# A change to a kernel

A Trainium2 kernel in raw Bass. Each change is traced through the code before it is run; then its result is given, and at the end why.

## The inputs

From the reference program:

~~~python
kernel_name = 'mk_hybrid_d1_jaxref_r8_972ff3'
~~~

The reference program's inputs, by name, type and shape:

~~~text
L0_attn_a_query: float32 [4, 512, 128]
L0_attn_a_W_qkv: float32 [384, 128]
L0_attn_a_b_qkv: float32 [384]
L0_attn_a_W_out: float32 [128, 128]
L0_attn_a_b_out: float32 [128]
L0_attn_a_weight_q: float32 [16, 3, 8]
L0_attn_a_weight_v: float32 [16, 3, 8]
L0_attn_b_Wq: float32 [128, 128]
L0_attn_b_bq: float32 [128]
L0_attn_b_Wk: float32 [128, 128]
L0_attn_b_bk: float32 [128]
L0_attn_b_Wv: float32 [128, 128]
L0_attn_b_bv: float32 [128]
L0_attn_b_Wo: float32 [128, 128]
L0_attn_b_bo: float32 [128]
L0_attn_b_Ws: float32 [16, 128]
L0_attn_b_bs: float32 [16]
L0_ffn_Wg: float32 [128, 8]
L0_ffn_W1: float32 [8, 128, 256]
L0_ffn_W2: float32 [8, 256, 128]
~~~

## The kernel

This version passes the check below. Parts that the changes do not touch are left out, as marked.

~~~python
from contextlib import ExitStack
import concourse.bass as bass
from concourse import mybir
F32 = mybir.dt.float32
F16 = mybir.dt.float16
BF16 = mybir.dt.bfloat16
ALU = mybir.AluOpType
ACT = mybir.ActivationFunctionType
AX_X = mybir.AxisListType.X
P = 128
B, L, D = 4, 512, 128
T = L // P
H, DH = 16, 8
GROUPS, HG = 4, 4
# ... lines 15 to 39 left out
UNITS = HG * T + HG + HG // 2
# ... lines 41 to 46 left out
NG = B * GROUPS
# ... lines 48 to 56 left out
def key_range(t):
    return max(t - 1, 0), min(t + 1, T - 1) + 1
def q_order():
    local = [divmod(w, T) for w in range(GLOBAL_W)]
    order = {w: (GPAIR * n, T + 1) for n, w in enumerate((2, 5))} | {w: (i, T) for i, w in enumerate((8, 11, 14, 17))}
    return [order[w] if w in order else local.pop(0) for w in range(UNITS_Q)]
def q_unit(g, w):
    if g >= 2:
        return Q_ORDER[w]
    if w < GLOBAL_W:
        return divmod(w, T)
    if w < TOP_W:
        return GPAIR * (w - GLOBAL_W), T + 1
    return w - TOP_W, T
Q_ORDER = q_order()
def scored(u):
    if u < UNITS:
        return UNITS_Q + FIRST_LEAD + (u + 1) * (UNITS_Q + LEAD - FIRST_LEAD) // UNITS
    return min(NG * UNITS_Q, UNITS_Q + LEAD + (u + 1) * UNITS_Q // UNITS)
def scored_beside(g, u):
    return range(scored(g * UNITS + u - 1), scored(g * UNITS + u))
def row_unit(u):
    return min(u // HG, T + 1), u - HG * min(u // HG, T + 1)
def row_of(unit):
    g, u = divmod(unit, UNITS)
    return g * ROWS + min(u // HG, T + 1)
NORM_AT, KV_AT, AGAIN_AT = 9, 13, 20
KV_ONE = 2
PAIR = 2
ROWS_SEL = PAIR * SLOT
MORE_ROUNDS = {(g, u) for g in range(1, 5) for u in range(0, UNITS, 2)} | {(5, u) for u in (0, 2, 4)}
A_PERIOD = 3
LANE_BEFORE = {2: 0, 3: 2}
GATE_SPREAD = ((0, 1, 2, 3, 4, 5),)
IN_RING, Y_RING = 8, 4
READ = 4
ROW_W = D + 16
UNUSED = 4096
class Wave:
    def __init__(self, tag, first, count):
        self.tag, self.first, self.count = tag, first, count
        self.jt = count * T
        self.nt = (2 * self.jt * P + E * (P - 1)) // P
        self.region = self.jt * P
        self.slots = E * self.region + P
    def holds(self, b):
        return self.first <= b < self.first + self.count
    def row_tiles(self, b):
        return slice((b - self.first) * T, (b - self.first + 1) * T)
EARLY = Wave("early", 2, 2)
LATE = Wave("late", 0, 3)
PAIRS = EARLY.first * E
NT_EARLY, NT = EARLY.nt, LATE.nt
WAVE = LATE.count
DENSE = (B - WAVE) * E
GATE_ONE = {1: (0, 1), 2: (2, 3), 3: (4, 5)}
ROUTE_PAIR, SLOTS_PAIR = {7: 2, 10: 3}, {7: 2, 10: 3}
TABLE_PAIR = {11: (0, 1), 12: (2,)}
C_PAIR = 8
ZERO_PAIR = {2: (1, 0), 3: (1, 1), 4: (1, 2), 5: (1, 3), 6: (0, 0), 7: (0, 1), 8: (0, 2), 9: (0, 3)}
C_TILE, SCORES_TILE, QKV_TILE, QK_TILE, VALUE_TILE = 2, 3, 7, {5: 0, 6: 1}, 4
ROUNDS_TILE = {i: 2 if i < 12 else 3 for i in range(4, NT_EARLY - 1)}
ROWS_TILE, STORE_TILE = 7, 12
C_AT = {(0, 11): ("turn", 2), (0, 16): ("turn", 3), (0, 18): ("score",),
        (1, 6): ("qkv", 2, 0), (1, 17): ("qkv", 2, 1), (2, 6): ("qkv", 2, 2), (2, 17): ("qkv", 2, 3),
        (3, 6): ("qkv", 3, 0), (3, 17): ("qkv", 3, 1), (4, 6): ("qkv", 3, 2), (6, 7): ("qkv", 3, 3)}
NORMS_C = {(0, 4): 2, (0, 7): 3}
BIAS_C = {3: 2, 7: 3}
TILES_AHEAD = (3, 2, 3, 3)
TILES_BESIDE = (5, 5, 5, 5, 0, 0, 0, 0)
SUM_AT = {6: (0, 1), 7: (2,)}
GATE_PARTS = 6
TAILS = {(4, 16): (0, 0), (5, 16): (0, 1), (6, 16): (0, 2), (7, 16): (0, 3),
         (8, 16): (1, 0), (9, 16): (1, 1), (10, 16): (1, 2), (11, 16): (1, 3),
         (12, 16): (2, 0), (12, 18): (2, 1), (13, 7): (2, 2), (13, 16): (2, 3)}
NORMS = {(6, 6): 0, (10, 6): 1, (13, 5): 2}
EXPS = {(7, 18): 0, (11, 18): 1, (13, 18): 2}
GATES = {(7, 19): (0, 0), (7, 21): (0, 1), (8, 1): (0, 2), (8, 3): (0, 3), (8, 5): (0, 4), (8, 6): (0, 5),
         (11, 19): (1, 0), (11, 21): (1, 1), (12, 1): (1, 2), (12, 3): (1, 3), (12, 5): (1, 4), (12, 6): (1, 5),
         (13, 19): (2, 0), (13, 21): (2, 1), (14, 1): (2, 2), (14, 3): (2, 3), (14, 5): (2, 4), (14, 6): (2, 5)}
# ... lines 137 to 144 stand in the diff
    for a in range(2, B):
        step = n + 1 - A_PERIOD * (a - 2)
        if (a, step) != (2, 0) and 0 <= step < 7:
            yield step, a
def shared_bank_uses():
    order = [("qk", 0), ("qk", 1), ("kv", 0), ("again", 0)]
    for g in range(NG):
        at = {NORM_AT: ("norm", g - 1)} if g else {KV_ONE: ("kv", 1)}
        if g + 2 < NG:
            at[qk_at(g)], at[KV_AT] = ("qk", g + 2), ("kv", g + 2)
        if g + 1 < NG:
            at[AGAIN_AT] = ("again", g + 1)
        if g == SEL_GROUP:
            at[SEL_AT] = ("sel",)
        for u in range(UNITS):
            if (g, u) in TAILS:
                at[u] = ("tail", *TAILS[g, u])
            if (g, u) in ROUTES:
                at[u] = ("route", ROUTES[g, u])
            if (g, u) in C_AT:
                at[u] = C_AT[g, u]
        order += [at[u] for u in sorted(at)]
    order += [("norm", NG - 1)] + [("tail", B - 1, k) for k in range(4)]
    uses = {}
    for u in order:
        uses[u] = len(uses)
    return uses
def tiles_ahead(k):
    first = sum(TILES_AHEAD[:k])
    return range(first, first + TILES_AHEAD[k])
def tiles_beside(m, half):
    first = sum(TILES_AHEAD) + sum(TILES_BESIDE[:m])
    middle, last = first + (TILES_BESIDE[m] + 1) // 2, first + TILES_BESIDE[m]
    return range(first, middle) if half == 0 else range(middle, last)
def down_bank(m):
    return 2 if m < DENSE // 2 or m % 2 == 0 else 3
def slot_count(w, slot):
    return len(range(slot, w.nt, Y_RING))
def build(nc, x, w_qv, w_out, haar, haar_inv, chan, rows, w_gate, w1, w2, w_qkv, w_s, w_o,
          ident, band_q, band_k, tri, iota, tie, kshift, out):
    ctx = ExitStack()
    with ctx:
        def sb(name, shape, dt=F32):
            return ctx.enter_context(nc.sbuf_tensor(name, shape, dt))
        def sem(name):
            return ctx.enter_context(nc.semaphore(name))
        WQV = sb("WQV", [P, 2 * D])
        WOUT = sb("WOUT", [P, D])
        HAAR = sb("HAAR", [P, P])
        HINV = sb("HINV", [P, P])
        CHAN = sb("CHAN", [P, 10])
        BS = sb("BS", [P, 2])
        PLACE = sb("PLACE", [P, B * H])
        ROW = sb("ROW", [P, 5 * D])
        WG = sb("WG", [P, E])
        W12 = sb("W12", [P, E + 1, HID + HALVES * D])
        W1 = W12[:, 0:E, 0:HID]
        W2 = W12[:, 0:E, HID:].rearrange("p e (h d) -> p e h d", h=HALVES)
        WQKV = sb("WQKV", [P, 3 * D])
        WS = sb("WS", [P, SLOT + H])
        WO = sb("WO", [P, D])
        IDENT = sb("IDENT", [P, P])
        BANDQ = sb("BANDQ", [P, 3 * P])
        BANDK = sb("BANDK", [P, 2, P], BF16)
        POS = sb("POS", [P, T, P])
        BANDK32, TRI32 = (POS[:, 2 * n:2 * n + 2, :].rearrange("p t s -> p (t s)") for n in range(2))
        SUM2 = sb("SUM2", [P, T * HG, DH])
        IOTA32 = SUM2[:, :, :].rearrange("p n d -> p (n d)")
        IDB = sb("IDB", [P, P], BF16)
        IDH = sb("IDH", [P, P], F16)
        TRI = sb("TRI", [P, 2, P], BF16)
        IOTA = sb("IOTA", [P, P], BF16)
        TIE = sb("TIE", [P, E, E])
        KSH = sb("KSH", [P, 3])
        WPROD = sb("WPROD", [P, 3])
        BQV = sb("BQV", [P, 2])
        HALF = sb("HALF", [P, T])
        ZERO = sb("ZERO", [P, 1])
        MEAN_C = sb("MEAN_C", [P, 2, T])
        X = sb("X", [P, B * T, D])
# ... lines 225 to 332 left out
        names = """x0_in haar_in first_in x1_in x_in rest_in bias_ready consts_ready
# ... lines 334 to 338 left out
            misc_full misc_free p2_done exp_done pv_done out_s att_done
            route x_sum
            t_xb t_mv t_rstd t_xn t_exp t_comb stored dve_step pool_step""".split()
        S = {n: sem(n) for n in names}
        F = [{n: sem(f"ffn{f}_{n}") for n in ("up", "relu", "square", "square_act", "down", "acc")}
             for f in range(2)]
        R = {w.tag: {n: sem(f"{w.tag}_{n}") for n in
                     """twice mask idx table zeroed scattered tile_id tile_t tile_xt tile_up tile_relu tile_sq tile_down tile_y
                     tile_in0 tile_in1 tile_in2 tile_in3 tile_in4 tile_in5 tile_in6 tile_in7
                     y_out0 y_out1 y_out2 y_out3""".split() + [f"y_in{b}" for b in range(w.count)]}
             for w in (EARLY, LATE)}
# ... lines 350 to 399 left out
        def _(sp):
# ... lines 401 to 478 left out
            spread(1)
            for g in range(NG):
                if g % GROUPS == GROUPS - 1 and g // GROUPS + 1 < B:
                    store_rows(g // GROUPS + 1)
                if g >= 2:
                    sp.wait_ge(S["misc_free"], free("qk", g) + 1)
                    spread(g)
                sp.wait_ge(S["misc_free"], free("kv", g) + 1)
                spread_top(g)
            sp.wait_ge(R["late"]["table"], 1)
            sp.wait_ge(R["late"]["scattered"], 16 * 2 * LATE.jt)
            sp.wait_ge(S["stack"], B)
            sp.wait_ge(S["stack_v"], B)
            sp.wait_ge(S["p2_done"], (NG - 2) * UNITS)
            for n in range(NT):
                if n % READ == 0:
                    read = tile_numbers(LATE, n)
                if n == HG:
                    sp.wait_ge(S["p2_done"], (NG - 1) * UNITS)
                tile_load(LATE, n, read[n % READ])
            def store(b):
                sp.dma_start(out[:, seq(b), :], X[:, seq(b), :]).then_inc(S["stored"], 16)
            sp.wait_ge(S["p2_done"], NG * UNITS)
            results(LATE)
            for b in range(WAVE):
                sp.wait_ge(S["x_sum"], EARLY.count + b + 1)
                store(b)
            sp.wait_ge(F[1]["acc"], DENSE)
            store(B - 1)
            sp.wait_ge(S["stored"], 16 * B)
        @block.gpsimd
        def _(pool):
            steps = Steps(pool, S["pool_step"])
            link = steps.link
            def rstd(n, b):
                m = stat_set(n, b)
                pool.wait_ge(S[n + "_mv"], b + 1)
                link(nc.gpsimd.tensor_scalar(VE[m][:, :], MV[m][:, :, 1], LN_EPS, None, ALU.add))
                power = nc.gpsimd.tensor_tensor(RSTD[m][:, :], VE[m][:, :], HALF[:, :], ALU.pow)
                if n == "c" and b >= EARLY.first:
                    mean = MEAN_C[:, b - EARLY.first, :]
                    link(power)
                    link(nc.gpsimd.tensor_scalar(mean, MV[m][:, :, 0], -1.0, None, ALU.mult))
                    nc.gpsimd.tensor_tensor(mean, mean, RSTD[m][:, :], ALU.mult).then_inc(S["c_rstd"], 1)
                else:
                    power.then_inc(S[n + "_rstd"], 1)
            def with_bias(b, row):
                bias = ROW[:, row * D:(row + 1) * D].unsqueeze(1).to_broadcast([P, T, D])
                return nc.gpsimd.tensor_tensor(XB[b % 2][:, :, :], X[:, seq(b), :], bias, ALU.add)
            def stacks(b):
                qst, kst = QST[b % 2], KST[b % 2]
                q, k = heads(QKV[:, seq(b), 0:D]), heads(QKV[:, seq(b), D:2 * D])
                if b >= 2:
                    pool.wait_ge(S["misc_full"], full("again", (b - 1) * GROUPS - 1))
                    nc.gpsimd.memset(qst[:, :, :, SHIFT:SHIFT + 3], 0.0)
                pool.wait_ge(S["stack_hi"], b + 1)
                nc.gpsimd.tensor_tensor(qst[:, :, :, 2 * DH:3 * DH], q, qst[:, :, :, 0:DH], ALU.subtract)
                nc.gpsimd.tensor_tensor(kst[:, :, :, DH:2 * DH], k, kst[:, :, :, 0:DH], ALU.subtract).then_inc(S["stack"], 1)
            def key_rows(b):
                pool.wait_ge(S["stack"], b + 1)
                pool.wait_ge(S["value_hi"], b + 1)
                kst = KST[b % 2][:].rearrange("p t h c -> p (t h c)").bitcast(F32).rearrange("p (n c) -> p n c", c=K_W)
                nc.gpsimd.tensor_copy(KV[:, :, :, 0:K_W].rearrange("p t h c -> p (t h) c"), kst).then_inc(S["kv_ready"], 1)
            def qkv_bias(b, g):
                pool.wait_ge(S["misc_free"], free("qkv", b, T - 1) + 1)
                x = QKV[:, seq(b), :]
                pool.wait_ge(S["att_done"], g)
                link(nc.gpsimd.tensor_tensor(VG[64:128, b, :], VG[64:128, b, :], ROW[64:128, 3 * D:4 * D], ALU.add))
                nc.gpsimd.tensor_tensor(x, x, ROW[:, D:4 * D].unsqueeze(1).to_broadcast([P, T, 3 * D]), ALU.add).then_inc(S["c_bias"], 1)
            def global_values(b):
                vgz = VGZ[b % 2]
                even = QKV[0:64, b * T, 2 * D:3 * D].rearrange("p (m two d) -> p m two d", two=2, d=DH)[:, :, 0, :]
                odd = VG[64:128, b, :].rearrange("p (m two d) -> p m two d", two=2, d=DH)[:, :, 1, :]
                pair = vgz[:, :, :].rearrange("p (m two) c -> p m two c", two=2)
                link(nc.gpsimd.tensor_copy(pair[0:64, :, 0, 2 * PART:2 * PART + DH], even))
                nc.gpsimd.tensor_copy(pair[64:128, :, 1, 2 * PART:2 * PART + DH], odd).then_inc(S["stack_v"], 1)
                pool.wait_ge(S["stack_v"], b + 1)
            def gather(g):
                if g % GROUPS == 0:
                    pool.wait_ge(S["kv_stored"], 16 * (g // GROUPS + 1))
# ... lines 559 to 564 stand in the diff
                        bounds_check=L * H - 1, oob_is_err=False).then_inc(GOT_IN[g % 2], 16)
            def gathered(g):
                pool.wait_ge(GOT_IN[g % 2], got_done(g))
                if g >= 3:
                    pool.wait_ge(S["pv_done"], (g - 3) * ROWS + T + 1)
                if g >= 2:
                    pool.wait_ge(S["misc_full"], full("kv", g - 2))
                nc.gpsimd.tensor_copy(VSEL[g % 3][:, :, PART:PART + DH], GOT[g % 2][:, :, K_W:K_W + DH])
                nc.gpsimd.tensor_copy(GOT_K[g % 2][:, :, :], GOT[g % 2][:, :, 0:K_W]).then_inc(S["got_k"], 1)
            def attended(g):
                pool.wait_ge(S["misc_free"], free("norm", g) + 1)
                link(nc.gpsimd.tensor_tensor(SUM2[:, :, :], NRM[:, :, 0, :], NRM[:, :, 1, :], ALU.add))
                c = g % GROUPS * HG * DH
                o = AT[:, :, c:c + HG * DH].rearrange("p t (i d) -> p t i d", i=HG)
                two = SUM2[:, :, :].rearrange("p (t i) d -> p t i d", t=T)
                third = NRM[:, :, 2, :].rearrange("p (t i) d -> p t i d", t=T)
                nc.gpsimd.tensor_tensor(o, two, third, ALU.add).then_inc(S["att_done"], 1)
            def scatter(w, b, n):
                j, k = w.row_tiles(b).start + n // 2, n % 2
                if n == 0:
                    pool.wait_ge(R[w.tag]["zeroed"], 16)
                    pool.wait_ge(R[w.tag]["idx"], b - w.first + 1)
                    pool.wait_ge(R[w.tag]["twice"], b - w.first + 1)
# ... lines 588 to 593 stand in the diff
                if w is EARLY:
                    pool.wait_ge(R[w.tag]["tile_id"], n + 1)
                i = n if w is EARLY else slot
                nc.gpsimd.indirect_dma_start(
                    YT[w.tag][:, :], bass.IndirectOffsetOnAxis(ap=IDY[w.tag][:, i:i + 1], axis=0), YST[w.tag][slot], None,
                    bounds_check=2 * w.jt * P - 1, oob_is_err=False).then_inc(Y_OUT[w.tag][slot], 16)
            nc.gpsimd.memset(ZERO[:, :], 0.0).then_inc(S["zero_ready"], 1)
            link(nc.gpsimd.memset(HALF[:, :], -0.5))
            rstd("a", 0)
            rstd("a", 1)
            pool.wait_ge(S["x0_in"], 16)
            pool.wait_ge(S["x1_in"], 16)
            pool.wait_ge(S["first_in"], 16 * 8)
            pool.wait_ge(S["a_xn"], 2)
            for b in range(2):
                with_bias(b, 0).then_inc(S["a_xb"], 1)
            rstd("a", 2)
            rstd("g", 0)
            rstd("g", 1)
            pool.wait_ge(S["rest_in"], REST)
            nc.gpsimd.tensor_copy(BANDK[:, :, :], BANDK32[:, :].rearrange("p (s i) -> p s i", s=2))
            nc.gpsimd.tensor_copy(TRI[:, :, :], TRI32[:, :].rearrange("p (s i) -> p s i", s=2))
            nc.gpsimd.tensor_copy(IOTA[:, :], IOTA32[:, :])
            nc.gpsimd.tensor_copy(IDB[:, :], IDENT[:, :])
            nc.gpsimd.tensor_copy(IDH[:, :], IDENT[:, :]).then_inc(S["consts_ready"], 1)
            pool.wait_ge(S["consts_ready"], 1)
            pool.wait_ge(S["x_in"], 16 * (B - 2))
            for b in range(2, B):
                pool.wait_ge(S["a_x1"], b - 1)
                with_bias(b, 0).then_inc(S["a_xb"], 1)
                if b == 2:
                    rstd("a", 3)
            rstd("g", 2)
            pool.wait_ge(S["act_zero2"], 1)
            for vsel in VSEL:
                nc.gpsimd.memset(vsel[:, :, PART + DH:PART + DH + 1], 1.0)
            for v32, vgz in zip(V32, VGZ):
                nc.gpsimd.memset(v32[:, :, :, DH:DH + 1], 1.0)
                pair = vgz[:, :, :].rearrange("p (m two) c -> p m two c", two=2)
                link(nc.gpsimd.memset(pair[0:64, :, 0, 2 * PART + DH:3 * PART], 1.0))
                link(nc.gpsimd.memset(pair[64:128, :, 1, 2 * PART + DH:3 * PART], 1.0))
            rstd("g", 3)
            for b in range(2, B):
                for n in range(2 * T):
                    scatter(EARLY, b, n)
                    if (b, n) == (2, T - 1):
                        rstd("c", 0)
            stacks(0)
            rstd("c", 1)
            for n in range(NT_EARLY):
                tile_out(EARLY, n)
                if n == ROWS_TILE:
                    key_rows(0)
            for slot in range(Y_RING):
                pool.wait_ge(Y_OUT["early"][slot], 16 * slot_count(EARLY, slot))
# ... lines 649 to 664 stand in the diff
                        rstd("t", a)
                if g % GROUPS == 2 and b and b + 1 < B:
# ... lines 667 to 672 stand in the diff
                    qkv_bias(BIAS_C[g], g)
                if g % GROUPS == 0 and b + 1 < B:
                    stacks(b + 1)
                    key_rows(b + 1)
# ... lines 677 to 687 stand in the diff
                if n == tiles_ahead(1)[-1]:
                    rstd("t", B - 1)
        @block.scalar
        def _(act):
            def a_step(s, a):
                hxt, qs, _, cs = CHAIN[a == 1]
                bank = CHAIN_BANK[a == 1]
                if s == 0:
                    act.wait_ge(S["a_haar"], a + 1)
                    nc.scalar.copy(hxt[:, :], bank[0][:, :]).then_inc(S["a_haar_s"], 1)
                elif s == 1:
                    act.wait_ge(S["a_qv"], 2 * a + 1)
                    src = bank[1][:, :].rearrange("p (t c) -> p t c", t=T)
                    dst = qs[:, :].rearrange("p (t c) -> p t c", t=T)
                    for lo, hi, w in BANDS:
                        if w is None:
                            nc.scalar.copy(dst[:, :, lo:hi], src[:, :, lo:hi]).then_inc(S["a_q_s"], 1)
                        else:
                            nc.scalar.activation(dst[:, :, lo:hi], src[:, :, lo:hi], ACT.Identity, scale=WPROD[:, w:w + 1],
                                                 bias=BQV[:, 0:1] if w == 0 else 0.0)
                elif s == 2:
                    act.wait_ge(S["a_coef"], a + 1)
                    nc.scalar.copy(cs[:, :], bank[0][:, :]).then_inc(S["a_coef_s"], 1)
                elif s == 5:
                    act.wait_ge(S["g_t"], a + 1)
                    nc.scalar.copy(XNT_ALL[:, cols(a)], BANK[7][:, :]).then_inc(S["g_t_s"], 1)
                    if EARLY.holds(a):
                        j = EARLY.row_tiles(a)
                        nc.scalar.copy(XROW["early"][:, 1, j, 0:D], XROW["early"][:, 0, j, 0:D]).then_inc(R["early"]["twice"], 1)
                elif s == 6:
                    act.wait_ge(S["g_sub"], a + 1)
                    nc.scalar.activation(GE[:, :, :], GL[:, :, :], ACT.Exp).then_inc(S["g_exp"], 1)
            def c_turned(c):
                if c >= EARLY.first:
                    act.wait_ge(S["misc_full"], full("turn", c))
                    nc.scalar.copy(XNT_ALL[:, cols(c)], MISC[:, :]).then_inc(S["misc_free"], 1)
                else:
                    act.wait_ge(S["c_t"], c + 1)
                    nc.scalar.copy(XNT_ALL[:, cols(c)], turn_bank(c)[:, :]).then_inc(S["c_t_s"], 1)
            def scores_out(w):
                if w:
                    act.wait_ge(S["misc_full"], full("score"))
                    act.wait_ge(S["sel_t"], w)
                else:
                    act.wait_ge(S["sel_score"], 1)
                nc.scalar.activation(SC[0:ROWS_SEL, 0:LH], MISC[0:ROWS_SEL, 0:LH], ACT.Identity,
                                     bias=BS[0:ROWS_SEL, 0:1]).then_inc(S["misc_free" if w else "sel_score_s"], 1)
            def tail(b, k):
                if k == 0:
                    act.wait_ge(S["misc_full"], full("tail", b, 0))
                    nc.scalar.activation(ATT[:, :], MISC[:, :], ACT.Copy, scale=1.0 / 3.0).then_inc(S["misc_free"], 1)
                elif k == 2:
                    act.wait_ge(S["misc_full"], full("tail", b, 2))
                    nc.scalar.copy(XNT_ALL[:, cols(b)], MISC[:, :]).then_inc(S["misc_free"], 1)
                    if b < WAVE:
                        j = slice(b * T, (b + 1) * T)
                        nc.scalar.copy(XROW["late"][:, 1, j, 0:D], XROW["late"][:, 0, j, 0:D]).then_inc(R["late"]["twice"], 1)
            def t_exp(b):
                act.wait_ge(S["misc_free"], free("tail", b, 3) + 1)
                nc.scalar.activation(GE[:, :, :], GL[:, :, :], ACT.Exp).then_inc(S["t_exp"], 1)
            def hidden(s, n):
                for hh in range(HALVES):
                    u = n * HALVES + hh
                    act.wait_ge(s["up"], u + 1)
                    if n >= 2:
                        act.wait_ge(s["square_act" if hh else "square"], n - 1)
                    nc.scalar.activation(RELU[u % 4][:, :], UP_BANK[hh][:, :], ACT.Relu).then_inc(s["relu"], 1)
                if n >= 2:
                    act.wait_ge(s["down"], n - 1)
                act.wait_ge(s["relu"], u)
                nc.scalar.activation(HID_T[n % 2][0][:, :], RELU[(u - 1) % 4][:, :], ACT.Square).then_inc(s["square"], 1)
                act.wait_ge(s["relu"], u + 1)
                nc.scalar.activation(HID_T[n % 2][1][:, :], RELU[u % 4][:, :], ACT.Square).then_inc(s["square_act"], 1)
            def zero(dst):
                n = dst.shape[1]
                return nc.scalar.copy(dst, ZERO[:, 0:1].to_broadcast([P, n]))
            def zero_keys(n, i):
                last = zero(KZ[n][i].bitcast(F32))
                if i == HG - 1:
                    last.then_inc(S["heads_zero"], 1)
# ... lines 768 to 895 left out
            def probability(g, u):
                r, n = row_unit(u)
                u += g * UNITS
                act.wait_ge(S["p2_done"], u + 1)
# ... lines 900 to 911 left out
            for g in range(NG):
                b = g // GROUPS + 1
                for u in range(UNITS):
                    probability(g, u)
                    if g + 2 < NG:
# ... lines 917 to 941 left out
                    if u == AGAIN_AT and g + 1 < NG:
                        transposed_again(g + 1)
            outputs(NG - 1)
# ... lines 945 to 964 left out
        def _(dve):
# ... lines 966 to 1225 left out
            def maxima(units):
                for v in units:
# ... lines 1228 to 1318 left out
            for g in range(NG):
                for u in range(UNITS):
# ... lines 1321 to 1339 left out
                    if (g, u) == (SEL_GROUP, SEL_AT + 1):
# ... lines 1341 to 1348 left out
                    if u == KV_AT + 1 and g + 2 < NG:
# ... lines 1350 to 1354 left out
            divide(NG - 1)
# ... lines 1356 to 1386 left out
        def _(pe):
# ... lines 1388 to 1564 left out
            def p2(g, r, n):
                u = g * UNITS + r * HG + n
# ... lines 1567 to 1584 left out
                last.then_inc(S["p2_done"], 1)
            def pv(g, r):
                count = HG // 2 if r == T + 1 else HG
                u = g * UNITS + r * HG
# ... lines 1589 to 1624 left out
            def turn_orders(bank):
                for n, rows_n in enumerate((BEST, TSEB)):
# ... lines 1627 to 1727 left out
            for g in range(NG):
                for u in range(UNITS):
# ... lines 1730 to 1739 left out
                    if u == qk_at(g) and g + 2 < NG:
# ... lines 1741 to 1750 left out
                    if (g, u) == (SEL_GROUP, SEL_AT):
# ... lines 1752 to 1761 left out
                    if u == KV_AT and g + 2 < NG:
# ... lines 1763 to 1765 left out
                    if u == AGAIN_AT and g + 1 < NG:
                        transpose_again(g + 1)
            pv(NG - 1, T + 1)
            tile_turn(LATE, 0)
            tile_up(LATE, 0)
            norm(NG - 1)
# ... lines 1772 to 1824 left out
    for level, first in ((3, 0), (3, 16), (2, 32), (1, 64)):
# ... lines 1826 to 1859 left out
~~~

## The check

Each version is built for the chip and then run in the instruction-level simulator with its race detector on. The run must end, and the outputs must be finite and agree with the reference within bounds. A version can fail by a data race, a semaphore race, a deadlock, NaN or inf, wrong values, a read of memory that it has not written, or a refusal by the build. The simulator fills memory that was never written with NaN and refuses most reads of bytes that still belong to an earlier tile.

## Change 1, to the kernel above

~~~diff
--- before.py
+++ after.py
@@ -137,8 +137,10 @@
 ROUTES = {(8, 7): 0, (12, 7): 1, (14, 6): 2}
 SLOTS_AT = {(8, 8): 0, (12, 8): 1, (14, 7): 2}
 TABLE_STEPS = {(14, 11): 0, (14, 14): 1, (14, 17): 2}
-SCATTERS = {9: (0, range(0, 4)), 10: (0, range(4, 8)), 13: (1, range(0, 8)), 14: (2, range(0, 8))}
+SCATTERS = {9: (0, 0, (11, 14, 17, 20)), 10: (0, 4, (11, 14, 17, 20)), 12: (1, 0, (12, 15, 18, 21)), 13: (1, 4, (11, 14, 17, 20)),
+            14: (2, 0, (11, 14, 17, 20)), 15: (2, 4, (1, 4, 7, 10))}
 SEL_GROUP, SEL_AT = 5, 7
+GATHER_AT = (2, 5, 8, 11)
 def a_steps(n):
     if n < 2:
         yield 5 + n, 1
@@ -559,6 +561,8 @@
                 if g >= 2:
                     pool.wait_ge(S["got_k"], g - 1)
                 for i in range(HG):
+                    if g >= 3:
+                        pool.wait_ge(S["p2_done"], (g - 3) * UNITS + GATHER_AT[i] + 1)
                     c = g * HG + i
                     nc.gpsimd.indirect_dma_start(
                         GOT[g % 2][:, i, :], None, KV_ROWS[g // GROUPS][:, :], bass.IndirectOffsetOnAxis(ap=CHOSEN[:, c:c + 1], axis=0),
@@ -588,6 +592,12 @@
                 nc.gpsimd.indirect_dma_start(
                     XS[w.tag][:, :], bass.IndirectOffsetOnAxis(ap=IDX[:, k, j:j + 1], axis=0), XROW[w.tag][:, k, j, :], None,
                     bounds_check=w.slots - 1, oob_is_err=False).then_inc(R[w.tag]["scattered"], 16)
+            def late_scatters(g):
+                if g in SCATTERS:
+                    a, first, units = SCATTERS[g]
+                    for n, u in enumerate(units):
+                        pool.wait_ge(S["p2_done"], g * UNITS + u + 1)
+                        scatter(LATE, a, first + n)
             def tile_out(w, n):
                 slot = n % Y_RING
                 pool.wait_ge(R[w.tag]["tile_y"], n + 1)
@@ -649,16 +659,18 @@
             global_values(0)
             pool.wait_ge(S["sel_done"], 1)
             gather(0)
+            gathered(0)
             gather(1)
             rstd("c", 2)
             rstd("c", 3)
-            gathered(0)
             gathered(1)
             gather(2)
             for g in range(NG):
                 if g == 1:
                     for a in range(2):
                         with_bias(a, 4).then_inc(S["t_xb"], 1)
+                if g == NG - 1:
+                    late_scatters(g)
                 b = g // GROUPS
                 for a in range(WAVE):
                     if (g, a) in ((6, 0), (10, 1), (13, 2)):
@@ -667,6 +679,8 @@
                     with_bias(b + 1, 4).then_inc(S["t_xb"], 1)
                 if g + 2 < NG:
                     gathered(g + 2)
+                if g + 3 < NG and g != SEL_GROUP:
+                    gather(g + 3)
                 if g:
                     attended(g - 1)
                 if g in BIAS_C:
@@ -677,11 +691,9 @@
                     global_values(b + 1)
                 if g == SEL_GROUP:
                     pool.wait_ge(S["sel_done"], 2)
-                if g + 3 < NG:
                     gather(g + 3)
-                if g in SCATTERS:
-                    for n in SCATTERS[g][1]:
-                        scatter(LATE, SCATTERS[g][0], n)
+                if g < NG - 1:
+                    late_scatters(g)
             attended(NG - 1)
             for n in range(NT):
                 tile_out(LATE, n)
~~~

### Trace

1. Hunks in order.
   - Constants: `SCATTERS` becomes `(a, first, units)` under keys 9, 10, 12, 13, 14, 15, and `GATHER_AT = (2, 5, 8, 11)` is new.
   - `gather(g)`: for `g >= 3`, a wait on `p2_done` before each of its four indirect DMAs into `GOT[g % 2]`.
   - `late_scatters(g)`: a new helper that waits on `p2_done` before each `scatter(LATE, ...)`.
   - Prelude: `gathered(0)` moves up between `gather(0)` and `gather(1)`.
   - Loop top: `late_scatters(15)` goes before the rest of trip 15.
   - Loop middle: `gather(g+3)` goes ahead of `attended(g-1)`, except at group 5.
   - Loop end: group 5 keeps its gather after `sel_done`; `late_scatters(g)` runs for `g < 15`.

2. Numbers. `UNITS = HG * T + HG + HG // 2` = 16 + 4 + 2 = 22, units 0 to 21; `NG` = 16. `p2` ends with `last.then_inc(S["p2_done"], 1)`, so "p2_done >= g*22+u+1" means that unit (g,u) is done. The largest unit named is 20. The largest target is 15*22+11 = 341, below the 352 that `sp.wait_ge(S["p2_done"], NG * UNITS)` already expects. No target is unreachable by count.

3. Are all late scatters still issued exactly once? a=0: n 0..3 at g=9, 4..7 at g=10. a=1: 0..3 at 12, 4..7 at 13. a=2: 0..3 at 14, 4..7 at 15. That is 24 DMAs of 16 each, 384. `LATE.jt` is 3*4 = 12, so `16 * 2 * LATE.jt` is 384. The counts agree.

4. Do scatters with n > 0 keep the ordering waits? `if n == 0:` waits `zeroed`, `idx` and `twice`. The n=0 half runs first in Pool's program for every a, and the waits sit on the issuing queue, so n=4 is covered. For a=1, moved from 13 to 12: `twice` comes from `tail(1, 2)` at (10,16), and `idx` from the slots step at (12,8). The first scatter waits for (12,12) and for `idx` >= 2. For a=2: `tail(2, 2)` at (13,7), slots at (14,7), scatter from (14,11). Neither source lies behind the scatter itself.

5. Does the new `gather` wait make a cycle? In trip g, `gather(g+3)` waits for p2 units (g,2), (g,5), (g,8), (g,11). What does PE need from Pool up to (g,11)?
   - The bank's `kv` for g+2 is at `KV_AT` = 13, and its `gathered(g + 2)` stands before the gather.
   - Trip 0: PE takes kv 1 at `KV_ONE` = 2, fed by `gathered(1)`, which is in the prelude. Pool is then free to wait for (0,2) and (0,11).
   - The norm of g-1 at unit 9 feeds `attended(g-1)`, which Pool reaches after (g,11). The reuse of `NRM` by that division needs `attended(g-2)`, finished in trip g-1.
   So PE reaches unit 11 without the work that now follows the gather.

6. Is `attended(g-1)` late for its reader? The first tail step sits at (4,16), (8,16) and (12,16), reading groups up to 3, 7 and 11. Pool does `attended(3)` in trip 4 after (4,11), and 11 < 16. That gap closes the question.

7. The blocks that follow `attended`: `stacks(b+1)`, `key_rows(b+1)`, `global_values(b+1)` in trips 0, 4, 8. Trip 0 now delays them past (0,11). `gather(4)` in trip 1 waits `kv_stored` 32. SP's `store_rows(1)` at its g=3 step lies after the kv wait for 2, freed around (0,13), so it does not depend on group 1. `gather(12)` in trip 9 waits for batch 3: `key_rows(3)` is in trip 8, and SP reaches `store_rows(3)` after kv 10, around (8,13). `stacks(2)` waits for again 3 at (2,20), long past by trip 4. The body of `store_rows` is left out; its place in the loop is what is used here.

8. Buffer reuse by the earlier gather. `gather(G)` overwrites `GOT[G % 2]`, last read by `gathered(G-2)`. `pool.wait_ge(S["got_k"], g - 1)` demands G-1 completions, that is through `gathered(G-2)`. The increment is on the K copy only, after the `VSEL` copy. The Trainium skill's GPSIMD page warns that consecutive Pool instructions are no barrier between the Q7 cores. A completed instruction has signalled on all eight cores, and each core takes its own share in order, so the earlier `VSEL` copy has read its bytes too. In trip g, `gathered(g+2)` now directly precedes the gather, but it uses the other parity. This ordering never rested on `attended`.

9. Group 5: `if g == SEL_GROUP:` holds the wait for `sel_done` 2 and then `gather(8)`, with `attended(4)` before it. Selection at (5,7) feeds `sel_done`; afterwards p2 (5,11) is awaited. `gathered(8)` in trip 6 precedes kv 8 at (6,13). For g = 13..15, `g + 3 < NG` is false and no gather is issued, so 16 gathers in all.

10. Prelude: is `gathered(0)` legal before `rstd("c", 2)` and before `gather(1)`? It waits only `GOT_IN[0]`, since g < 2. It writes the value columns `PART:PART + DH` of `VSEL[0]`, disjoint from the memset column `PART + DH`, with `act_zero2` already awaited. `GOT_K[0]` has had no earlier use in the printed code. `rstd("c", ...)` is only delayed by one gather's completion, which depends on nothing behind it. `gather(2)` still follows both `gathered` calls, so each `GOT_IN` semaphore carries one gather at a time.

11. Do scatter waits stall Pool past a need? Trip 12 holds Pool to (12,21); the next Pool duties are `rstd("t", 2)`, which the normalization at (13,5) needs, then `gathered(15)` for kv 15 at (13,13). Trip 9 holds to (9,20), and `gathered(12)` is due by (10,13). In trip 15 scatters at units 1, 4, 7, 10 come before `attended(14)`. The division of group 14 at (15,9) needs `attended(13)`, done in trip 14 before its scatters. Late tiles on PE start after the loop, so nothing before (15,10) awaits the last scatter.

12. Names and operands: the DMAs themselves are unchanged; the new waits are plain semaphore waits on Pool with one in-order incrementer. Whether unseen lines read `SCATTERS` in its old shape cannot be told; printed uses are all converted.

13. Weighing: no count, reuse or wait cycle fails. The riskiest new access is the earlier `gather(g+3)` write into `GOT`, closed by `pool.wait_ge(S["got_k"], g - 1)`; the riskiest wait is p2 (g,11) ahead of `attended(g-1)`, closed by the first tail standing at unit 16. The forecast is a pass, with the remaining doubt a deadlock through PE or Act lines left out.

Verdict before the run: it passes the check (chance of passing: 88 in 100).

### Result

The version failed with a data race.

~~~text
RaceCondition: Serialization hazard (Pool instruction with Q7 core 4 reading SBUF partitions 64-79 then Pool instruction with Q7 core 0 reading SBUF partitions 64-79): the earlier instruction completes at semaphore $159 >= 128 and engine Pool has only waited for $159 >= 64 when the current instruction issues; two Q7 cores both reading, or both writing, the same 16 SBUF partitions at the same time can corrupt data and hang the Pool engine (seen on trn2 hardware). Make the Pool engine wait for the earlier instruction's completion before it issues the current one.
Earlier instruction:
I-1598 :  PL DMACopy out=[dt.float32@GOT1_set+72:[[96, 128], [1, 24]]] in=[dt.float32@kv_rows0_set:[[24, 8192], [1, 24]], dt.uint32@CHOSEN_set+15:[[64, 128], [1, 1]], R[Pool_val_8191_1596]] queue=qPoolDynamic mode=Copy oob_is_err=False cce_op=AluOpType.bypass single_packet=False ant_dge_precooked=False  update:S[got1]+=16
Current instruction:
I-1607 :  PL TensorCopy wait:S[pool_step]>=23 out=[dt.float32@VGZ1_set+32818:[[512, 64], [64, 8], [1, 8]]] in=[dt.float32@VG_set+32904:[[512, 64], [16, 8], [1, 8]]]  update:S[stack_v]++1
~~~

## Trying a fix

The message names two Pool instructions. `CHOSEN_set+15` is c = 3*4+3, the last DMA of `gather(3)`; core 4 reads its offsets in partitions 64-79. The TensorCopy is the second copy of `global_values(1)`; its operand starts at partition 64, so core 0 reads 64-79. `gather(1)` and `gather(3)` raise `got1` to 64 and 128; `gathered(1)` waited only for 64. The added `gather(g + 3)` ahead of `attended(g - 1)` leaves it in flight in trip 0; formerly it followed `global_values(b + 1)`. Trips 4 and 8 repeat this, and `qkv_bias` starts an add at partition 64 in trips 3 and 7. Each needs the new gather's full count first. Waiting at these two calls keeps the gathers early, which moving them back would not.

~~~diff
--- before.py
+++ after.py
@@ -685,8 +685,10 @@
                     attended(g - 1)
                 if g in BIAS_C:
+                    pool.wait_ge(GOT_IN[(g + 3) % 2], got_done(g + 3))
                     qkv_bias(BIAS_C[g], g)
                 if g % GROUPS == 0 and b + 1 < B:
                     stacks(b + 1)
                     key_rows(b + 1)
+                    pool.wait_ge(GOT_IN[(g + 3) % 2], got_done(g + 3))
                     global_values(b + 1)
                 if g == SEL_GROUP:
~~~

The waits cover gathers 3, 7 and 11 before `global_values` and 6 and 10 before `qkv_bias`, all already issued in the same trip, so neither wait depends on later Pool work. The counts are those that `gathered(g + 3)` uses, and no later gather has yet raised that semaphore. Late scatters start in trip 9, after the last operand starting at partition 64. The remaining risk is a race or deadlock from the moved scatters or the held Pool queue, hidden behind this first message. Chance of passing: 84 in 100.

The patched version passed the check.

The run confirms that the waits remove the reported race; it ran only in the simulator, not on a chip. The pairs in trips 3, 4, 7 and 8 were mended from the code, and no run tested either hunk alone. The patch cures the fault. It gives up the overlap between the gather's flight and `global_values` or `qkv_bias`, including the even copy on partitions 0-63, which did not need the wait.

## Why change 1 failed

The rule comes from the message: two Q7 cores that both read, or both write, the same 16 partitions need a completion wait between their instructions. In a Pool compute instruction the cores count from the operand's start partition. The waits on `p2_done` order a gather's issue, not its completion. Before the change, `gathered(g + 2)` closed each outstanding gather early in the trip, before any start-64 operation. The message says that this kind of hazard was seen on trn2 hardware.

The trace in hindsight. Step 7 is where it went wrong. It saw that "Trip 0 now delays them past (0,11)" and tested `global_values(b+1)` only for deadlock, never for what Pool still had in flight. Step 8 looked at Q7 cores but only for `GOT` reuse, where every operand starts at partition 0. Step 12 dismissed the rest with "the DMAs themselves are unchanged", so the offset operand `CHOSEN[:, c:c + 1]` was never treated as a read that stays open until `GOT_IN` completes. Step 13 therefore named the wrong riskiest access. The patched version puts that completion wait in front of the two calls.

The counts in steps 3 and 9 and the largest target in step 2 recount correctly: 384, 16 gathers and 341. One statement in step 2 is false: "The largest unit named is 20", since `SCATTERS` names unit 21 under key 12, as step 11 itself uses; the largest target stays 341.

To carry over. When an indirect DMA on Pool's queue moves earlier, list the Pool compute instructions up to the wait on its completion. Any whose input operand starts at a partition other than 0 puts different Q7 cores on partitions that the DMA's offset read may still be using.
